# A change to a kernel

A Trainium2 kernel in raw Bass. Each change is traced through the code before it is run; then its result is given, and at the end why.

## The inputs

From the reference program:

~~~python
kernel_name = 'mk_metaformer_d1_conv_nchw512_r4_369be5'
_drawn_inputs = setup_inputs
def setup_inputs(seed: int=0):
    np.random.seed(seed)
    _w = jnp.asarray
    def _rec_inputs():
        import jax
        import jax.numpy as jnp
        _gk = jax.random.key(seed)
        x = -0.000125 + 0.9999 * jax.random.normal(jax.random.fold_in(_gk, 1), (16, 128, 16, 16), jnp.float32)
        return x
    x = _rec_inputs()
    def _L0_conv_setup():
        import jax, jax.numpy as jnp
        import numpy as np
        EPS = 1e-08
        def _compute_W(V, C, eps=EPS):
            W = jnp.eye(C, dtype=V.dtype)
            def step(W, v):
                v = v / (jnp.linalg.norm(v) + eps)
                W = W - 2.0 * jnp.outer(v, v @ W)
                return (W, None)
            W, _ = jax.lax.scan(step, W, V)
            return W
        key = jax.random.key(seed)
        k1, k2 = jax.random.split(key)
        x = jax.random.normal(k1, (16, 128, 16, 16), dtype=jnp.float32)
        V = jax.random.normal(k2, (32, 128), dtype=jnp.float32)
        return {'x': x, 'V': V}
    _L0_conv_all = _L0_conv_setup()
    _L0_conv_in = {k: v for k, v in _L0_conv_all.items() if k in ('V',)}
    del _L0_conv_all
    def _L0_ffn_setup():
        import jax, jax.numpy as jnp
        import numpy as np
        NUM_EXPERTS = 32
        GROUP_SIZE = 4
        NUM_GROUPS = NUM_EXPERTS // GROUP_SIZE
        C_CAP = 1.0
        key = jax.random.key(seed)
        ks = jax.random.split(key, 5)
        B, S, H = (16, 512, 128)
        D_FF = int(H * 4 * (2.0 / 3.0))
        x = jax.random.normal(ks[0], (B, S, H), dtype=jnp.float32)
        W_router = jax.random.normal(ks[1], (H, NUM_EXPERTS), dtype=jnp.float32) * (1.0 / np.sqrt(H))
        b_router = jnp.zeros((NUM_EXPERTS,), dtype=jnp.float32)
        W_up = jax.random.normal(ks[2], (NUM_GROUPS, H, D_FF), dtype=jnp.float32) * (1.0 / np.sqrt(H))
        b_up = jnp.zeros((NUM_GROUPS, D_FF), dtype=jnp.float32)
        W_down = jax.random.normal(ks[3], (NUM_EXPERTS, D_FF, H), dtype=jnp.float32) * (1.0 / np.sqrt(D_FF))
        b_down = jnp.zeros((NUM_EXPERTS, H), dtype=jnp.float32)
        return {'x': x, 'W_router': W_router, 'b_router': b_router, 'W_up': W_up, 'b_up': b_up, 'W_down': W_down, 'b_down': b_down}
    _L0_ffn_all = _L0_ffn_setup()
    _L0_ffn_in = {k: v for k, v in _L0_ffn_all.items() if k in ('W_router', 'b_router', 'W_up', 'b_up', 'W_down', 'b_down')}
    del _L0_ffn_all
    return {'x': x, 'L0_conv_V': _L0_conv_in['V'], 'L0_ffn_W_router': _L0_ffn_in['W_router'], 'L0_ffn_b_router': _L0_ffn_in['b_router'], 'L0_ffn_W_up': _L0_ffn_in['W_up'], 'L0_ffn_b_up': _L0_ffn_in['b_up'], 'L0_ffn_W_down': _L0_ffn_in['W_down'], 'L0_ffn_b_down': _L0_ffn_in['b_down']}
def setup_inputs(seed=0):
    import zlib
    import numpy as np
    out = dict(_drawn_inputs(seed))
    spreads = {'L0_ffn_b_router': (0.0, 0.8), 'L0_ffn_b_up': (0.0, 0.8), 'L0_ffn_b_down': (0.0, 0.765)}
    factors = {}
    for name, (base, spread) in spreads.items():
        noise = np.random.default_rng([zlib.crc32(name.encode()), seed]).standard_normal(out[name].shape)
        drawn = base * np.exp(spread * noise) if base else spread * noise
        out[name] = jnp.asarray(drawn.astype(out[name].dtype))
    for name, factor in factors.items():
        out[name] = (out[name] * factor).astype(out[name].dtype)
    return out
~~~

## The kernel

This version passes the check below. Parts that the changes do not touch are left out, as marked.

~~~python
import numpy as np
from contextlib import ExitStack
import concourse.bass as bass
from concourse import mybir
IMAGES, C, SIDE = 16, 128, 16
PIX = SIDE * SIDE
TOK = IMAGES * PIX
E = 32
K = TOK // E
GROUPS = 8
PER = E // GROUPS
DFF = 341
HH = 32
P = 128
CH = TOK // 512
TPC = 4
TILES = TOK // P
ROW = C + E
FF = [(0, 128), (128, 128), (256, DFF - 256)]
FR = DFF - 256
LEVELS = 5
FLOOR = 2.0 ** -102
LOW_EXP, EXP_ROUNDS, MAN_ROUNDS = -16, 4, 7
ROUNDS = EXP_ROUNDS + MAN_ROUNDS
FULL_EXP_ROUNDS, FULL_MAN_ROUNDS = 7, 23
QUARTERS = P // E
CANDS = 8 * QUARTERS
# ... lines 28 to 39 left out
CH16_COLS = 4 * P
DVE_KEYS = 544
LEAD, CLOSING = 16, 0.8
AHEAD = 16
ACT_KEYS = CH * P - DVE_KEYS
def constants():
    i = np.arange(P)
    a = np.zeros((P, C32_COLS), np.float32)
    a[:, slice(*C32["ident"])] = np.eye(P)
    a[:, slice(*C32["centre"])] = np.eye(P) - 1.0 / P
    a[:HH, slice(*C32["two_eye"])] = 2 * np.eye(HH)
    r = np.arange(HH)
    for l in range(LEVELS):
        m = (r[:, None] >> (l + 1) == r[None, :] >> (l + 1)) & ((r[:, None] >> l & 1) == 0) & ((r[None, :] >> l & 1) == 1)
        a[:HH, C32["merge"][0] + l * HH:C32["merge"][0] + (l + 1) * HH] = m.T
        if l == 0:
            a[:HH, slice(*C32["merge0"])] = m
    a[:, C32["tile_start"][0]] = (i % TILES) * P
    a[:, C32["slot_col"][0]] = i
    b = np.zeros((P, C16_COLS), np.float32)
    b[:, slice(*C16["ident"])] = np.eye(P)
    b[:, slice(*C16["tri"])] = i[:, None] <= i[None, :]
    b[:, slice(*C16["slots"])] = i[None, :]
    h = np.zeros((P, CH16_COLS), np.float16)
    u, e = i // E, i % E
    h[:, 0:P] = e[:, None] == e[None, :]
    h[:, P:2 * P] = (e[:, None] == e[None, :]) & (u[:, None] < u[None, :])
    q, t = i // TILES, i % TILES
    h[:, 2 * P:3 * P] = (q[:, None] == q[None, :]) & (t[:, None] < t[None, :])
    h[:, 3 * P:] = -0.5 * (e[:, None] == e[None, :])
    return a, b.astype(np.float16), h
def metaformer_block(nc, x, V, w_router, b_router, w_up, b_up, w_down, b_down, c32, c16, ch16, out):
    f32, f16, i32 = mybir.dt.float32, mybir.dt.float16, mybir.dt.int32
    ALU, ACT, AX = mybir.AluOpType, mybir.ActivationFunctionType, mybir.AxisListType
    rows = nc.dram_tensor("token_rows", (TOK, ROW), f32, kind="Internal").ap()
    acc = [nc.dram_tensor(f"acc{i}", (TOK, C), f32, kind="Internal").ap() for i in range(2)]
    ctx = ExitStack()
    with ctx:
        def sb(name, shape, dt=f32):
            return ctx.enter_context(nc.sbuf_tensor(name, shape, dt))
        def pb(name, shape, dt=f32):
            return ctx.enter_context(nc.psum_tensor(name, shape, dt))
        def sem(name):
            return ctx.enter_context(nc.semaphore(name))
# ... lines 84 to 86 left out
        def c_(name, n=P):
            return k32[0:n, slice(*C32[name])]
# ... lines 89 to 96 left out
        X = sb("X", [P, CH, 512])
# ... lines 98 to 101 left out
        v_t = sb("v_t", [P, HH])
        v_c = sb("v_c", [HH, C])
        gm = sb("gm", [HH, LEVELS, HH])
# ... lines 105 to 108 left out
        v_vb = sb("v_vb", [HH, C + E])
        t_vb = sb("t_vb", [HH, C + E])
        cb = sb("cb", [P, C + E])
        warm = sb("warm", [1, 2])
        router = sb("router", [P, E])
        router_b = sb("router_b", [P, E])
        stage_w = sb("stage_w", [P, C + 2 * E])
        bn1 = sb("bn1", [P, CH, TPC, 6])
        mv1 = sb("mv1", [P, CH, TPC, 2])
        ve1 = sb("ve1", [P, CH, TPC])
        rs1 = sb("rs1", [P, CH, TPC])
        bn2 = sb("bn2", [P, CH, TPC, 6])
        mv2 = sb("mv2", [P, CH, TPC, 2])
        ve2 = sb("ve2", [P, CH, TPC])
        rs2 = sb("rs2", [P, CH, TPC])
        nb2 = sb("nb2", [P, CH, TPC])
        mhalf = sb("mhalf", [P, TPC])
        x1 = sb("x1", [P, TILES, C])
        xf = sb("xf", [P, TILES, C])
        mx = sb("mx", [P, CH, TPC])
        sm = sb("sm", [P, CH, TPC])
        rsm = sb("rsm", [P, CH, TPC])
        S = sb("S", [P, TILES, E])
# ... lines 132 to 166 left out
        after = sb("after", [P, GROUPS, P], f16)
# ... lines 168 to 181 left out
        xT = xg[:, :, :].rearrange("p e c -> p (e c)")[:, 0:TOK].rearrange("p (g u c) -> p g u c", g=CH, u=TPC)
        lg = act[:, 0, :, :].rearrange("p j n -> p (j n)")[:, 0:CH * P].rearrange("p (g u e) -> p g u e", g=CH, u=TPC)
        pr = act[:, 1, :, :].rearrange("p j n -> p (j n)")[:, 0:CH * P].rearrange("p (g u e) -> p g u e", g=CH, u=TPC)
        y0, y1, ysum, yo = x1, xf, x1, X
        PZ = pb("PZ", [P, 4, 512])
        PT = pb("PT", [P, 2, 512])
        PM = pb("PM", [P, 2, 512])
# ... lines 189 to 192 left out
        s_x = [sem(f"x_loaded{g}") for g in range(CH)]
# ... lines 194 to 196 left out
        s_zero = sem("zero_ready")
        s_set = sem("w_setup_pe")
        s_setv = sem("w_setup_dve")
        s_seta = sem("w_setup_act")
        s_fill = sem("fills_ready")
        s_wst = sem("stage_w_ready")
        s_wones = sem("warm_one_ready")
# ... lines 204 to 220 left out
        s_bias = sem("logits_biased")
# ... lines 222 to 224 left out
        dch = sem("dve_chain")
        ach = sem("act_chain")
        pch = sem("pool_chain")
        s_xt = sem("x_transposed")
        s_xts = sem("x_transposed_in_sbuf")
        s_z = sem("mixed_ready")
        s_st1 = sem("channel_stats_ready")
        s_rs1 = sem("channel_rstd_ready")
        s_x1 = sem("residual_ready")
        s_st2 = sem("token_stats_ready")
        s_rs2 = sem("token_rstd_ready")
        s_xf = sem("normalised_ready")
        s_zfree = sem("mixed_used")
        s_lg = sem("logits_ready")
        s_exp = sem("exp_ready")
# ... lines 240 to 277 left out
        def down_bank(e):
            return (PZ[:, 2, 0:C], PZ[:, 3, 0:C], PM[:, 1, 0:C])[e % 3]
        def b4(t):
            return t.unsqueeze(2).to_broadcast([P, TPC, E])
        def per_chunk(t, g):
            return t[:, g * TPC:(g + 1) * TPC, :]
        @block.sync
        def _(sp):
            sp.dma_start(v_raw[:, :], V).then_inc(s_v, 16)
            sp.dma_start(k32[:, :], c32).then_inc(s_const, 16)
            for g in range(CH):
                sp.dma_start(X[:, g, :].rearrange("p (u n) -> p u n", u=TPC), x_v[g // 2, g % 2]).then_inc(s_x[g], 16)
            sp.dma_start(k16[:, :], c16).then_inc(s_const16, 16)
            sp.dma_start(kh16[:, :], ch16).then_inc(s_const16, 16)
            sp.dma_start(wup[:, :, :], w_up.rearrange("g c f -> c g f")).then_inc(s_wup, 16)
            for j, (f0, fn) in enumerate(FF):
                sp.dma_start(bup[0:fn, j, :], b_up[f0:f0 + fn, :]).then_inc(s_bup, 16)
            for j in range(2):
                sp.dma_start(wdn[:, :, j, :], w_down[:, j * P:(j + 1) * P, :].rearrange("e f c -> f e c")).then_inc(s_wdn, 16)
            sp.dma_start(wdn2[0:FR, :, :], w_down[:, 2 * P:DFF, :].rearrange("e f c -> f e c")).then_inc(s_wdn, 16)
            sp.dma_start(wdn2[FR:FR + 1, :, :], b_down.rearrange("(o e) c -> o e c", o=1)).then_inc(s_wdn, 16)
            sp.wait_ge(s_zero, 1)
            for q in range(4):
                sp.dma_start(acc[1][q * 1024:(q + 1) * 1024, :].rearrange("(p k) c -> p (k c)", p=P), zero[:, :]).then_inc(s_acc1, 16)
            for g in range(CH + 2):
                if g < CH:
                    sp.wait_ge(s_x1, TPC * (g + 1))
                    sp.dma_start(acc_v[0][g], per_chunk(x1, g)).then_inc(s_acc0, 16)
                    sp.wait_ge(s_xf, TPC * (g + 1))
                    sp.dma_start(rows_v[g, :, :, 0:C], per_chunk(xf, g)).then_inc(s_rows_x, 16)
                if g >= 2:
                    sp.wait_ge(s_S, g - 1)
                    sp.dma_start(rows_v[g - 2, :, :, C:ROW], per_chunk(S, g - 2)).then_inc(s_rows_s, 16)
            for i in range(2):
                sp.wait_ge(s_sc[i], 16 * (E // 2))
            for g in range(CH):
                sp.dma_start(per_chunk(y0, g), acc_v[0][g]).then_inc(s_y[g], 16)
                if g == 0:
                    sp.wait_ge(s_rows_x, 16 * CH)
                sp.dma_start(per_chunk(y1, g), acc_v[1][g]).then_inc(s_y[g], 16)
            for g in range(CH):
                sp.wait_ge(s_yo, g + 1)
                sp.dma_start(out_v[g // 2, g % 2], yo[:, g, :].rearrange("p (u n) -> p u n", u=TPC)).then_inc(s_out, 16)
            sp.wait_ge(s_out, 16 * CH)
        @block.gpsimd
        def _(pool):
            nch = [0]
            def link(ins):
                nch[0] += 1
                ins.then_inc(pch, 1)
                pool.wait_ge(pch, nch[0])
            link(nc.gpsimd.memset(mhalf[:, :], -0.5))
            nc.gpsimd.memset(zero[:, :], 0.0).then_inc(s_zero, 1)
            for g in range(CH):
                pool.wait_ge(s_st1, 2 * (g + 1))
                link(nc.gpsimd.tensor_scalar(ve1[:, g, :], mv1[:, g, :, 1], 1e-6, None, ALU.add))
                nc.gpsimd.tensor_tensor(rs1[:, g, :], ve1[:, g, :], mhalf[:, :], ALU.pow).then_inc(s_rs1, 1)
            for g in range(CH + 2):
                if g < CH:
                    pool.wait_ge(s_st2, g + 1)
                    link(nc.gpsimd.tensor_scalar(ve2[:, g, :], mv2[:, g, :, 1], 1e-5, None, ALU.add))
                    link(nc.gpsimd.tensor_tensor(rs2[:, g, :], ve2[:, g, :], mhalf[:, :], ALU.pow))
                    link(nc.gpsimd.tensor_tensor(nb2[:, g, :], mv2[:, g, :, 0], rs2[:, g, :], ALU.mult))
                    nc.gpsimd.tensor_scalar(nb2[:, g, :], nb2[:, g, :], -1.0, None, ALU.mult).then_inc(s_rs2, 1)
                    pool.wait_ge(s_zfree, g + 1)
                    L = lg[:, g, :, :]
                    link(nc.gpsimd.tensor_tensor(L, L, b4(rs2[:, g, :]), ALU.mult))
                    if g == 0:
                        pool.wait_ge(s_router, 32)
                    nc.gpsimd.tensor_tensor(L, L, router_b[:, :].unsqueeze(1).to_broadcast([P, TPC, E]), ALU.add).then_inc(s_bias, 1)
                if g >= 2:
                    pool.wait_ge(s_smr, g - 1)
                    nc.gpsimd.tensor_tensor(per_chunk(S, g - 2), pr[:, g - 2, :, :], b4(rsm[:, g - 2, :]), ALU.mult).then_inc(s_S, 1)
            pool.wait_ge(s_S, CH)
            nc.gpsimd.memset(act[64:P, :, 2, :], 1.0).then_inc(s_fill, 1)
            def gather(e):
                pool.wait_ge(s_idx, e + 1)
                nc.gpsimd.indirect_dma_start(
                    out=xg[:, e, :], out_offset=None, in_=rows[:, :],
                    in_offset=bass.IndirectOffsetOnAxis(ap=idx[:, e:e + 1], axis=0)).then_inc(s_g[e // PER], 16)
            def scatter(e):
                pool.wait_ge(s_eo, e + 1)
                if e >= 2:
                    pool.wait_ge(s_sc[e % 2], 16 * (e // 2))
                nc.gpsimd.indirect_dma_start(
                    out=acc[e % 2][:, :], out_offset=bass.IndirectOffsetOnAxis(ap=idx[:, e:e + 1], axis=0),
                    in_=eo[:, e, :], in_offset=None, compute_op=ALU.add).then_inc(s_sc[e % 2], 16)
            pool.wait_ge(s_rows_x, 16 * CH)
            pool.wait_ge(s_rows_s, 16 * CH)
            pool.wait_ge(s_acc0, 16 * CH)
            pool.wait_ge(s_acc1, 16 * 4)
            gathered = 0
            for e in range(E):
                while gathered < min(E, LEAD + int(CLOSING * e)):
                    gather(gathered)
                    gathered += 1
                scatter(e)
        @block.scalar
        def _(a):
            nch = [0]
            def link(ins):
                nch[0] += 1
                ins.then_inc(ach, 1)
                a.wait_ge(ach, nch[0])
# ... lines 382 to 387 left out
            def copy_x(g):
                a.wait_ge(s_xt, g + 1)
                nc.scalar.activation(xT[:, g, :, :], PT[:, g % 2, :].rearrange("p (u c) -> p u c", u=TPC), ACT.Copy).then_inc(s_xts, 1)
            def normalise(g):
                a.wait_ge(s_rs2, g + 1)
                for u in range(TPC):
                    nc.scalar.activation(xf[:, g * TPC + u, :], x1[:, g * TPC + u, :], ACT.Identity,
                                         bias=nb2[:, g, u:u + 1], scale=rs2[:, g, u:u + 1]).then_inc(s_xf, 1)
            def exps(g):
                a.wait_ge(s_lg, g + 1)
                nc.scalar.activation(pr[:, g, :, :], lg[:, g, :, :], ACT.Exp).then_inc(s_exp, 1)
            for g in range(CH):
                copy_x(g)
            def keys(g):
                a.wait_ge(s_sT, g + 1)
                nc.scalar.activation(key[:, g, :], PM[:, g % 2, 0:P], ACT.Copy, bias=FLOOR).then_inc(s_key, 1)
            for g in range(CH + 3):
                if g < CH:
                    normalise(g)
                if 1 <= g <= CH:
                    exps(g - 1)
                if g >= 3:
                    keys(g - 3)
            a.wait_ge(s_key, CH)
            for j in range(ROUNDS):
                a.wait_ge(s_cand, j + 1)
                with nc.allow_low_precision(reason="a sum of at most ACT_KEYS signs is exact in float16"):
                    nc.scalar.activation(junk_a[:, :], keys2[:, DVE_KEYS:CH * P], ACT.Sign, bias=cand[:, 0:1], scale=-1.0,
                                         accum_out=cnt_a[:, 0:1]).then_inc(s_cnta, 1)
            a.wait_ge(s_selp, 2)
            nc.scalar.activation(selT_v[:, CH // 2:CH, :, :], PT[:, 1, 0:256].bitcast(f16).rearrange("p (g u e) -> p g u e", g=CH // 2, u=TPC),
# ... lines 419 to 442 left out
        def _(v):
            nch = [0]
            def link(ins):
                nch[0] += 1
                ins.then_inc(dch, 1)
                v.wait_ge(dch, nch[0])
            halves = []
            def stats1():
                n = len(halves)
                if n:
                    g, u0, at = halves[-1]
                    v.wait_ge(dch, at)
                    for u in (u0, u0 + 1):
                        ins = nc.vector.bn_aggr(mv1[:, g, u, :], bn1[:, g, u, :])
                    ins.then_inc(s_st1, 1)
                if n < 2 * CH:
                    g, u0 = n // 2, 2 * (n % 2)
                    v.wait_ge(s_xts, g + 1)
                    for u in (u0, u0 + 1):
                        ins = nc.vector.bn_stats(bn1[:, g, u, :], xT[:, g, u, :])
                    nch[0] += 1
                    ins.then_inc(dch, 1)
                    halves.append((g, u0, nch[0]))
            nc.vector.memset(warm[:, 0:1], 1.0).then_inc(s_wones, 1)
            v.wait_ge(s_v, 16)
            nc.vector.scalar_tensor_tensor(v_sq[:, :], v_raw[:, :], 1.0, v_raw[:, :], ALU.mult, ALU.mult, accum_out=v_norm[:, 0:1]).then_inc(s_vsq, 1)
            v.wait_ge(s_const, 16)
            nc.vector.tensor_copy(cb[:, 0:C], centre)
            v.wait_ge(s_set, 1)
            nc.vector.tensor_copy(cb[:, C:C + E], PM[:, 1, 0:E])
            nc.vector.tensor_copy(stage_w[:, C + E:C + 2 * E], PM[:, 1, 0:E]).then_inc(s_setv, 1)
            v.wait_ge(s_seta, 1)
            link(nc.vector.tensor_scalar(v_norm[:, 1:2], v_norm[:, 1:2], 1e-8, None, ALU.add))
            link(nc.vector.reciprocal(v_norm[:, 2:3], v_norm[:, 1:2]))
            nc.vector.tensor_scalar(v_vb[:, 0:C], v_raw[:, :], v_norm[:, 2:3], None, ALU.mult).then_inc(s_setv, 1)
            v.wait_ge(s_set, 2)
            nc.vector.tensor_copy(v_t[:, :], PM[:, 0, 0:HH]).then_inc(s_setv, 1)
            stats1()
            v.wait_ge(s_set, 3)
            link(nc.vector.tensor_tensor(gm[:, :, :], PM[0:HH, 1, 0:HH].unsqueeze(1).to_broadcast([HH, LEVELS, HH]),
                                         c_("merge", HH).rearrange("p (l h) -> p l h", l=LEVELS), ALU.mult))
            link(nc.vector.tensor_tensor(g0[:, :], PM[0:HH, 1, 0:HH], c_("merge0", HH), ALU.mult))
            nc.vector.scalar_tensor_tensor(Tt[:, :], gm[:, 0, :], -4.0, c_("two_eye", HH), ALU.mult, ALU.add)
            nc.vector.scalar_tensor_tensor(Tm[:, :], g0[:, :], -4.0, c_("two_eye", HH), ALU.mult, ALU.add).then_inc(s_setv, 1)
            stats1()
            v.wait_ge(s_set, 4)
            nc.vector.tensor_copy(v_c[:, :], PM[0:HH, 0, 0:C])
            nc.vector.tensor_copy(v_vb[:, C:C + E], PM[0:HH, 0, C:C + E]).then_inc(s_setv, 1)
            for l in range(1, LEVELS):
                stats1()
                v.wait_ge(s_set, 3 + 2 * l)
                nc.vector.tensor_copy(Am[:, :], PM[0:HH, 0, 0:HH]).then_inc(s_setv, 1)
                stats1()
                v.wait_ge(s_set, 4 + 2 * l)
                nc.vector.tensor_tensor(Tm[:, :], Tm[:, :], PM[0:HH, 1, 0:HH], ALU.subtract)
                nc.vector.tensor_tensor(Tt[:, :], Tt[:, :], PM[0:HH, 1, HH:2 * HH], ALU.subtract).then_inc(s_setv, 1)
            n = 2 + 2 * LEVELS
            stats1()
            v.wait_ge(s_set, n + 1)
            nc.vector.tensor_copy(t_vb[:, :], PM[0:HH, 0, 0:C + E]).then_inc(s_setv, 1)
            stats1()
            v.wait_ge(s_set, n + 2)
            nc.vector.tensor_tensor(stage_w[:, 0:C + E], cb[:, :], PM[:, 1, 0:C + E], ALU.subtract).then_inc(s_wst, 1)
            while len(halves) < 2 * CH:
                stats1()
            stats1()
            def zview(g, lo, n):
                return PZ[:, 2 * (g % 2):2 * (g % 2) + 2, 0:2 * (C + 2 * E)].rearrange("p k (w c) -> p k w c", w=2)[:, :, :, lo:lo + n]
            def residual(g):
                v.wait_ge(s_z, g + 1)
                v.wait_ge(s_rs1, g + 1)
                for u in range(TPC):
                    z = PZ[:, 2 * (g % 2) + u // 2, (u % 2) * (C + 2 * E):(u % 2) * (C + 2 * E) + C]
                    nc.vector.scalar_tensor_tensor(x1[:, g * TPC + u, :], z, rs1[:, g, u:u + 1], xT[:, g, u, :],
                                                   ALU.mult, ALU.add).then_inc(s_x1, 1)
            def stats2(g):
                v.wait_ge(s_x1, TPC * (g + 1))
                for u in range(TPC):
                    ins = nc.vector.bn_stats(bn2[:, g, u, :], x1[:, g * TPC + u, :])
                link(ins)
                for u in range(TPC):
                    ins = nc.vector.bn_aggr(mv2[:, g, u, :], bn2[:, g, u, :])
                ins.then_inc(s_st2, 1)
            def b22(t):
                return t.rearrange("p (k w) -> p k w", k=2).unsqueeze(3).to_broadcast([P, 2, 2, E])
            def logits(g):
                L22 = lg[:, g, :, :].rearrange("p (k w) e -> p k w e", k=2)
                ins = nc.vector.tensor_tensor(L22, zview(g, C, E), b22(rs1[:, g, :]), ALU.mult)
                nch[0] += 1
                ins.then_inc(dch, 1)
                return nch[0]
            def logits_sum(g, at):
                L22 = lg[:, g, :, :].rearrange("p (k w) e -> p k w e", k=2)
                v.wait_ge(dch, at)
                nc.vector.tensor_tensor(L22, L22, zview(g, C + E, E), ALU.add).then_inc(s_zfree, 1)
            def less_max(g):
                v.wait_ge(s_bias, g + 1)
                link(nc.vector.tensor_reduce(mx[:, g, :], lg[:, g, :, :], AX.X, ALU.max))
                nc.vector.tensor_tensor(lg[:, g, :, :], lg[:, g, :, :], b4(mx[:, g, :]), ALU.subtract).then_inc(s_lg, 1)
            def softmax_scale(g):
                v.wait_ge(s_exp, g + 1)
                link(nc.vector.tensor_reduce(sm[:, g, :], pr[:, g, :, :], AX.X, ALU.add))
                nc.vector.reciprocal(rsm[:, g, :], sm[:, g, :]).then_inc(s_smr, 1)
            for g in range(CH + 2):
                if g < CH:
                    residual(g)
                    at = logits(g)
                    stats2(g)
                    logits_sum(g, at)
                if 1 <= g <= CH:
                    less_max(g - 1)
                if 2 <= g <= CH + 1:
                    softmax_scale(g - 2)
            v.wait_ge(s_key, CH)
            nc.vector.memset(cand[:, :], 2.0 ** (LOW_EXP + 2 ** (EXP_ROUNDS - 1))).then_inc(s_cand, 1)
            REACHED = float(K - 2 * ACT_KEYS)
            for j in range(ROUNDS):
                v.wait_ge(s_cand, j + 1)
                nc.vector.tensor_scalar(junk[:, :], keys2[:, 0:DVE_KEYS], cand[:, 0:1], None, ALU.is_ge, ALU.add, accum_out=cnt[:, 0:1]).then_inc(s_cnt, 1)
                v.wait_ge(s_sum, j + 1)
                if j < EXP_ROUNDS:
# ... lines 564 to 616 left out
                def full_link(ins, i=0, each=0):
                    nfull[0] += 1
                    ins.then_inc(s_full, 1)
                    v.wait_ge(s_full, i * each + nfull[0])
                def full_count(n):
                    nc.vector.tensor_scalar(gt[:, :], keys2, above[:, 0:1], None, ALU.is_ge, ALU.add, accum_out=cnt[:, 0:1]).then_inc(s_fcnt, 1)
                    v.wait_ge(s_fsum, n)
# ... lines 624 to 659 left out
            def one_hot(g):
                link(nc.vector.tensor_scalar(after[:, g, :], slots16, base[:, g:g + 1], None, ALU.is_ge))
                nc.vector.scalar_tensor_tensor(onehot[:, g, :], slots16, bend[:, g:g + 1], after[:, g, :], ALU.is_lt, ALU.mult).then_inc(s_oh, 1)
            def token_number(e):
                if e >= E:
                    return
                v.wait_ge(s_find, e + 1)
                link(nc.vector.tensor_scalar(junk2[:, :], PZ[:, e % 2, 0:P], c_("slot_col"), None, ALU.is_le, ALU.add,
                                             accum_out=below[:, e:e + 1]))
                nc.vector.tensor_tensor(idx[:, e:e + 1], below[:, e:e + 1], PZ[:, e % 2, P:P + 1], ALU.add).then_inc(s_idx, 1)
                if e % PER == PER - 1 and e // PER + 2 < GROUPS:
                    one_hot(e // PER + 2)
# ... lines 672 to 675 left out
            for e in range(E):
                v.wait_ge(s_dn, e + 1)
                nc.vector.tensor_scalar(eo[:, e, :], down_bank(e), xg[:, e, C + e:C + e + 1], None, ALU.mult).then_inc(s_eo, 1)
                token_number(e + AHEAD)
            for g in range(CH):
                v.wait_ge(s_y[g], 32)
                nc.vector.tensor_tensor(per_chunk(ysum, g), per_chunk(y0, g), per_chunk(y1, g), ALU.add).then_inc(s_ys, 1)
        @block.tensor
        def _(pe):
            mm = nc.tensor.matmul
            half = [0]
            def x_transpose():
                g, u0 = half[0] // 2, 2 * (half[0] % 2)
                half[0] += 1
                if g == CH:
                    return
                if u0 == 0:
                    pe.wait_ge(s_x[g], 16)
                    if g >= 2:
                        pe.wait_ge(s_xts, g - 1)
                for u in (u0, u0 + 1):
                    ins = nc.tensor.transpose(PT[:, g % 2, u * P:(u + 1) * P], X[:, g, u * P:(u + 1) * P], ident)
                if u0:
                    ins.then_inc(s_xt, 1)
            pe.wait_ge(s_const, 16)
            pe.wait_ge(s_router, 32)
            v_n = v_vb[:, 0:C]
            mm(PM[:, 1, 0:E], centre, router[:, :], start=True, stop=True).then_inc(s_set, 1)
            x_transpose()
            x_transpose()
            pe.wait_ge(s_setv, 2)
            nc.tensor.transpose(PM[:, 0, 0:HH], v_n, c_("ident", HH)[:, 0:HH]).then_inc(s_set, 1)
            pe.wait_ge(s_setv, 3)
            mm(PM[0:HH, 1, 0:HH], v_t[:, :], v_t[:, :], start=True, stop=True).then_inc(s_set, 1)
            x_transpose()
            mm(PM[0:HH, 0, 0:C + E], v_t[:, :], cb[:, :], start=True, stop=True).then_inc(s_set, 1)
            x_transpose()
            pe.wait_ge(s_setv, 5)
            for l in range(1, LEVELS):
                mm(PM[0:HH, 0, 0:HH], gm[:, l, :], Tm[:, :], start=True, stop=True).then_inc(s_set, 1)
                x_transpose()
                pe.wait_ge(s_setv, 4 + 2 * l)
                mm(PM[0:HH, 1, 0:HH], Tt[:, :], Am[:, :], start=True, stop=True)
                mm(PM[0:HH, 1, HH:2 * HH], Am[:, :], Tt[:, :], start=True, stop=True).then_inc(s_set, 1)
                x_transpose()
                pe.wait_ge(s_setv, 5 + 2 * l)
            n = 3 + 2 * LEVELS
            mm(PM[0:HH, 0, 0:C + E], Tt[:, :], v_vb[:, :], start=True, stop=True).then_inc(s_set, 1)
            x_transpose()
            pe.wait_ge(s_setv, n + 1)
            mm(PM[:, 1, 0:C + E], v_c[:, :], t_vb[:, :], start=True, stop=True).then_inc(s_set, 1)
            while half[0] < 2 * CH:
                x_transpose()
            def keys_transpose(g):
                pe.wait_ge(s_S, g + 1)
                if g >= 2:
                    pe.wait_ge(s_key, g - 1)
                nc.tensor.transpose(PM[:, g % 2, 0:P], per_chunk(S, g).rearrange("p u e -> p (u e)"), ident).then_inc(s_sT, 1)
            pe.wait_ge(s_wst, 1)
            for g in range(CH + 3):
                if g < CH:
                    if g >= 2:
                        pe.wait_ge(s_zfree, g - 1)
                    W_ = C + 2 * E
                    for u in range(TPC):
                        ins = mm(PZ[:, 2 * (g % 2) + u // 2, (u % 2) * W_:(u % 2 + 1) * W_], X[:, g, u * P:(u + 1) * P], stage_w[:, :],
                                 start=True, stop=True)
                    ins.then_inc(s_z, 1)
                if g >= 3:
                    keys_transpose(g - 3)
            pe.wait_ge(s_key, CH)
            pe.wait_ge(s_const16, 32)
            for j in range(ROUNDS):
                pe.wait_ge(s_cnt, j + 1)
                mm(PM[:, 0, 0:1], same_expert, cnt[:, 0:1], start=True, stop=False)
                pe.wait_ge(s_cnta, j + 1)
                mm(PM[:, 0, 0:1], half_same_expert, cnt_a[:, 0:1], start=False, stop=True).then_inc(s_sum, 1)
            pe.wait_ge(s_top8, 1)
            nc.tensor.transpose(PT[0:8, 0, 0:P], top8[:, :], ident).then_inc(s_top8t, 1)
# ... lines 755 to 793 left out
            def find(e):
                if e >= E:
                    return
                g, q = e // PER, e % PER
                pe.wait_ge(s_oh, g + 1)
                if e == 0:
                    pe.wait_ge(s_cuma, GROUPS // 2)
                if e >= 2:
                    pe.wait_ge(s_idx, e - 1)
                r = slice(q * TILES, (q + 1) * TILES)
                mm(PZ[:, e % 2, 0:P + 1], onehot[r, g, :], cum[r, g, 0:P + 1], start=True, stop=True).then_inc(s_find, 1)
            for e in range(AHEAD - PER):
                find(e)
            def gathered_transpose(g):
                pe.wait_ge(s_g[g], 16 * PER)
                if g >= 1:
                    pe.wait_ge(s_gTs, g)
                for q in range(PER):
                    ins = nc.tensor.transpose(PT[:, 0, q * P:(q + 1) * P], xg[:, g * PER + q, 0:C], ident)
                ins.then_inc(s_gT, 1)
            def up(g):
                pe.wait_ge(s_gTs, g + 1)
                for j, (f0, fn) in enumerate(FF):
                    n = 3 * g + j
                    if n >= 2:
                        pe.wait_ge(s_act, n - 1)
                    dst = PT[0:fn, 1, :] if n % 2 == 0 else PM[0:fn, 0, :]
                    mm(dst, wup[:, g, f0:f0 + fn], xgT[:, g % 2, :], start=True, stop=True).then_inc(s_up, 1)
            def down(g):
                pe.wait_ge(s_act, 3 * (g + 1))
                for q in range(PER):
                    e = g * PER + q
                    if e >= 3:
                        pe.wait_ge(s_eo, e - 2)
                    for j in range(3):
                        w = wdn[:, e, j, :] if j < 2 else wdn2[:, e, :]
                        k = P if j < 2 else FR + 1
                        ins = mm(down_bank(e), act[0:k, g % 2, j, q * P:(q + 1) * P], w, start=(j == 0), stop=(j == 2))
                    ins.then_inc(s_dn, 1)
                    find(e + AHEAD)
# ... lines 834 to 852 left out
_INS = ["x", "L0_conv_V", "L0_ffn_W_router", "L0_ffn_b_router", "L0_ffn_W_up", "L0_ffn_b_up", "L0_ffn_W_down", "L0_ffn_b_down"]
def kernel(**inputs):
# ... lines 855 to 861 left out
    args = [nc.dram_tensor(f"in_{n}", a.shape, mybir.dt.from_np(a.dtype), kind="ExternalInput").ap() for n, a in arrays.items()]
    out = nc.dram_tensor("out_0", (IMAGES, C, PIX), mybir.dt.float32, kind="ExternalOutput").ap()
# ... lines 864 to 867 left out
~~~

## The check

Each version is built for the chip and then run in the instruction-level simulator with its race detector on. The run must end, and the outputs must be finite and agree with the reference within bounds. A version can fail by a data race, a semaphore race, a deadlock, NaN or inf, wrong values, a read of memory that it has not written, or a refusal by the build. The simulator fills memory that was never written with NaN and refuses most reads of bytes that still belong to an earlier tile. The race detector takes semaphore waits and drains, with what follows from them, as order. Queue order serves between TensorE's matmuls and transposes, except in the row-tile case below; on another engine it does not order a compute instruction's write after an earlier compute instruction's read, whatever the distance. It also counts as data races, when nothing orders them, two engines on one PSUM bank and 32-partition quadrant, reads included; two matmuls from different row tiles of one tiling mode into one bank and quadrant; and two Pool instructions in which different Q7 cores both read or both write the same 16 partitions, the cores being counted from each operand's start partition. A wait on an engine's compute instruction covers its earlier compute instructions. Most reads of SBUF or PSUM bytes last written under another tensor's name are refused, padding included.

## Change 1, to the kernel above

~~~diff
--- before.py
+++ after.py
@@ -40,6 +40,8 @@
 CH16_COLS = 4 * P
 DVE_KEYS = 544
 LEAD, CLOSING = 16, 0.8
+XAHEAD = 4
+KEYS_LAG = 5
 AHEAD = 16
 ACT_KEYS = CH * P - DVE_KEYS
 def constants():
@@ -121,11 +123,12 @@
         mv2 = sb("mv2", [P, CH, TPC, 2])
         ve2 = sb("ve2", [P, CH, TPC])
         rs2 = sb("rs2", [P, CH, TPC])
+        mneg = sb("mneg", [P, CH, TPC])
         nb2 = sb("nb2", [P, CH, TPC])
         mhalf = sb("mhalf", [P, TPC])
         x1 = sb("x1", [P, TILES, C])
         xf = sb("xf", [P, TILES, C])
-        mx = sb("mx", [P, CH, TPC])
+        mn = sb("mn", [P, CH, TPC])
         sm = sb("sm", [P, CH, TPC])
         rsm = sb("rsm", [P, CH, TPC])
         S = sb("S", [P, TILES, E])
@@ -197,6 +200,7 @@
         s_zero = sem("zero_ready")
         s_set = sem("w_setup_pe")
         s_setv = sem("w_setup_dve")
+        s_vc = sem("v_products_ready")
         s_seta = sem("w_setup_act")
         s_fill = sem("fills_ready")
         s_wst = sem("stage_w_ready")
@@ -328,23 +332,25 @@
                 pool.wait_ge(pch, nch[0])
             link(nc.gpsimd.memset(mhalf[:, :], -0.5))
             nc.gpsimd.memset(zero[:, :], 0.0).then_inc(s_zero, 1)
-            for g in range(CH):
-                pool.wait_ge(s_st1, 2 * (g + 1))
+            def channel_rstd(g):
+                pool.wait_ge(s_st1, TPC * (g + 1))
                 link(nc.gpsimd.tensor_scalar(ve1[:, g, :], mv1[:, g, :, 1], 1e-6, None, ALU.add))
                 nc.gpsimd.tensor_tensor(rs1[:, g, :], ve1[:, g, :], mhalf[:, :], ALU.pow).then_inc(s_rs1, 1)
+            for g in range(XAHEAD):
+                channel_rstd(g)
             for g in range(CH + 2):
                 if g < CH:
                     pool.wait_ge(s_st2, g + 1)
-                    link(nc.gpsimd.tensor_scalar(ve2[:, g, :], mv2[:, g, :, 1], 1e-5, None, ALU.add))
                     link(nc.gpsimd.tensor_tensor(rs2[:, g, :], ve2[:, g, :], mhalf[:, :], ALU.pow))
-                    link(nc.gpsimd.tensor_tensor(nb2[:, g, :], mv2[:, g, :, 0], rs2[:, g, :], ALU.mult))
-                    nc.gpsimd.tensor_scalar(nb2[:, g, :], nb2[:, g, :], -1.0, None, ALU.mult).then_inc(s_rs2, 1)
+                    nc.gpsimd.tensor_tensor(nb2[:, g, :], mneg[:, g, :], rs2[:, g, :], ALU.mult).then_inc(s_rs2, 1)
                     pool.wait_ge(s_zfree, g + 1)
                     L = lg[:, g, :, :]
                     link(nc.gpsimd.tensor_tensor(L, L, b4(rs2[:, g, :]), ALU.mult))
                     if g == 0:
                         pool.wait_ge(s_router, 32)
-                    nc.gpsimd.tensor_tensor(L, L, router_b[:, :].unsqueeze(1).to_broadcast([P, TPC, E]), ALU.add).then_inc(s_bias, 1)
+                    nc.gpsimd.tensor_tensor(L, L, router_b[:, :].unsqueeze(1).to_broadcast([P, TPC, E]), ALU.subtract).then_inc(s_bias, 1)
+                if 2 <= g < 2 + CH - XAHEAD:
+                    channel_rstd(XAHEAD - 2 + g)
                 if g >= 2:
                     pool.wait_ge(s_smr, g - 1)
                     nc.gpsimd.tensor_tensor(per_chunk(S, g - 2), pr[:, g - 2, :, :], b4(rsm[:, g - 2, :]), ALU.mult).then_inc(s_S, 1)
@@ -395,19 +401,24 @@
                                          bias=nb2[:, g, u:u + 1], scale=rs2[:, g, u:u + 1]).then_inc(s_xf, 1)
             def exps(g):
                 a.wait_ge(s_lg, g + 1)
-                nc.scalar.activation(pr[:, g, :, :], lg[:, g, :, :], ACT.Exp).then_inc(s_exp, 1)
-            for g in range(CH):
+                for u in range(TPC):
+                    ins = nc.scalar.activation(pr[:, g, u, :], lg[:, g, u, :], ACT.Exp, bias=mn[:, g, u:u + 1], scale=-1.0,
+                                               accum_out=sm[:, g, u:u + 1])
+                ins.then_inc(s_exp, 1)
+            for g in range(XAHEAD):
                 copy_x(g)
             def keys(g):
                 a.wait_ge(s_sT, g + 1)
                 nc.scalar.activation(key[:, g, :], PM[:, g % 2, 0:P], ACT.Copy, bias=FLOOR).then_inc(s_key, 1)
-            for g in range(CH + 3):
+            for g in range(CH + KEYS_LAG):
+                if g + XAHEAD < CH:
+                    copy_x(g + XAHEAD)
+                if 1 <= g <= CH:
+                    exps(g - 1)
                 if g < CH:
                     normalise(g)
-                if 1 <= g <= CH:
-                    exps(g - 1)
-                if g >= 3:
-                    keys(g - 3)
+                if g >= KEYS_LAG:
+                    keys(g - KEYS_LAG)
             a.wait_ge(s_key, CH)
             for j in range(ROUNDS):
                 a.wait_ge(s_cand, j + 1)
@@ -446,72 +457,68 @@
                 nch[0] += 1
                 ins.then_inc(dch, 1)
                 v.wait_ge(dch, nch[0])
-            halves = []
-            def stats1():
-                n = len(halves)
-                if n:
-                    g, u0, at = halves[-1]
-                    v.wait_ge(dch, at)
-                    for u in (u0, u0 + 1):
-                        ins = nc.vector.bn_aggr(mv1[:, g, u, :], bn1[:, g, u, :])
-                    ins.then_inc(s_st1, 1)
-                if n < 2 * CH:
-                    g, u0 = n // 2, 2 * (n % 2)
-                    v.wait_ge(s_xts, g + 1)
-                    for u in (u0, u0 + 1):
-                        ins = nc.vector.bn_stats(bn1[:, g, u, :], xT[:, g, u, :])
-                    nch[0] += 1
-                    ins.then_inc(dch, 1)
-                    halves.append((g, u0, nch[0]))
+            tiles = []
+            def stats1(n=1):
+                for _ in range(n):
+                    t = len(tiles)
+                    if t:
+                        v.wait_ge(dch, tiles[-1])
+                        nc.vector.bn_aggr(mv1[:, (t - 1) // TPC, (t - 1) % TPC, :], bn1[:, (t - 1) // TPC, (t - 1) % TPC, :]).then_inc(s_st1, 1)
+                    if t < TILES:
+                        g, u = t // TPC, t % TPC
+                        if u == 0:
+                            v.wait_ge(s_xts, g + 1)
+                        nc.vector.bn_stats(bn1[:, g, u, :], xT[:, g, u, :]).then_inc(dch, 1)
+                        nch[0] += 1
+                        tiles.append(nch[0])
             nc.vector.memset(warm[:, 0:1], 1.0).then_inc(s_wones, 1)
             v.wait_ge(s_v, 16)
             nc.vector.scalar_tensor_tensor(v_sq[:, :], v_raw[:, :], 1.0, v_raw[:, :], ALU.mult, ALU.mult, accum_out=v_norm[:, 0:1]).then_inc(s_vsq, 1)
             v.wait_ge(s_const, 16)
             nc.vector.tensor_copy(cb[:, 0:C], centre)
             v.wait_ge(s_set, 1)
-            nc.vector.tensor_copy(cb[:, C:C + E], PM[:, 1, 0:E])
-            nc.vector.tensor_copy(stage_w[:, C + E:C + 2 * E], PM[:, 1, 0:E]).then_inc(s_setv, 1)
+            nc.vector.tensor_scalar(cb[:, C:C + E], PM[:, 1, 0:E], -1.0, None, ALU.mult)
+            nc.vector.tensor_scalar(stage_w[:, C + E:C + 2 * E], PM[:, 1, 0:E], -1.0, None, ALU.mult).then_inc(s_setv, 1)
             v.wait_ge(s_seta, 1)
             link(nc.vector.tensor_scalar(v_norm[:, 1:2], v_norm[:, 1:2], 1e-8, None, ALU.add))
             link(nc.vector.reciprocal(v_norm[:, 2:3], v_norm[:, 1:2]))
             nc.vector.tensor_scalar(v_vb[:, 0:C], v_raw[:, :], v_norm[:, 2:3], None, ALU.mult).then_inc(s_setv, 1)
             v.wait_ge(s_set, 2)
             nc.vector.tensor_copy(v_t[:, :], PM[:, 0, 0:HH]).then_inc(s_setv, 1)
-            stats1()
             v.wait_ge(s_set, 3)
-            link(nc.vector.tensor_tensor(gm[:, :, :], PM[0:HH, 1, 0:HH].unsqueeze(1).to_broadcast([HH, LEVELS, HH]),
-                                         c_("merge", HH).rearrange("p (l h) -> p l h", l=LEVELS), ALU.mult))
+            nc.vector.tensor_tensor(gm[:, :, :], PM[0:HH, 1, 0:HH].unsqueeze(1).to_broadcast([HH, LEVELS, HH]),
+                                    c_("merge", HH).rearrange("p (l h) -> p l h", l=LEVELS), ALU.mult)
             link(nc.vector.tensor_tensor(g0[:, :], PM[0:HH, 1, 0:HH], c_("merge0", HH), ALU.mult))
             nc.vector.scalar_tensor_tensor(Tt[:, :], gm[:, 0, :], -4.0, c_("two_eye", HH), ALU.mult, ALU.add)
             nc.vector.scalar_tensor_tensor(Tm[:, :], g0[:, :], -4.0, c_("two_eye", HH), ALU.mult, ALU.add).then_inc(s_setv, 1)
-            stats1()
             v.wait_ge(s_set, 4)
-            nc.vector.tensor_copy(v_c[:, :], PM[0:HH, 0, 0:C])
-            nc.vector.tensor_copy(v_vb[:, C:C + E], PM[0:HH, 0, C:C + E]).then_inc(s_setv, 1)
+            nc.vector.tensor_copy(v_c[:, :], PZ[0:HH, 0, 0:C])
+            nc.vector.tensor_copy(v_vb[:, C:C + E], PZ[0:HH, 0, C:C + E]).then_inc(s_vc, 1)
             for l in range(1, LEVELS):
-                stats1()
+                if l > 2:
+                    stats1()
                 v.wait_ge(s_set, 3 + 2 * l)
                 nc.vector.tensor_copy(Am[:, :], PM[0:HH, 0, 0:HH]).then_inc(s_setv, 1)
-                stats1()
+                if l > 1:
+                    stats1()
                 v.wait_ge(s_set, 4 + 2 * l)
                 nc.vector.tensor_tensor(Tm[:, :], Tm[:, :], PM[0:HH, 1, 0:HH], ALU.subtract)
                 nc.vector.tensor_tensor(Tt[:, :], Tt[:, :], PM[0:HH, 1, HH:2 * HH], ALU.subtract).then_inc(s_setv, 1)
             n = 2 + 2 * LEVELS
-            stats1()
+            stats1(1)
             v.wait_ge(s_set, n + 1)
             nc.vector.tensor_copy(t_vb[:, :], PM[0:HH, 0, 0:C + E]).then_inc(s_setv, 1)
-            stats1()
+            stats1(2)
             v.wait_ge(s_set, n + 2)
             nc.vector.tensor_tensor(stage_w[:, 0:C + E], cb[:, :], PM[:, 1, 0:C + E], ALU.subtract).then_inc(s_wst, 1)
-            while len(halves) < 2 * CH:
-                stats1()
-            stats1()
+            stats1(XAHEAD * TPC - len(tiles))
             def zview(g, lo, n):
                 return PZ[:, 2 * (g % 2):2 * (g % 2) + 2, 0:2 * (C + 2 * E)].rearrange("p k (w c) -> p k w c", w=2)[:, :, :, lo:lo + n]
             def residual(g):
-                v.wait_ge(s_z, g + 1)
                 v.wait_ge(s_rs1, g + 1)
                 for u in range(TPC):
+                    if u % 2 == 0:
+                        v.wait_ge(s_z, 2 * g + u // 2 + 1)
                     z = PZ[:, 2 * (g % 2) + u // 2, (u % 2) * (C + 2 * E):(u % 2) * (C + 2 * E) + C]
                     nc.vector.scalar_tensor_tensor(x1[:, g * TPC + u, :], z, rs1[:, g, u:u + 1], xT[:, g, u, :],
                                                    ALU.mult, ALU.add).then_inc(s_x1, 1)
@@ -519,38 +526,56 @@
                 v.wait_ge(s_x1, TPC * (g + 1))
                 for u in range(TPC):
                     ins = nc.vector.bn_stats(bn2[:, g, u, :], x1[:, g * TPC + u, :])
-                link(ins)
+                nch[0] += 1
+                ins.then_inc(dch, 1)
+                return nch[0]
+            def aggregate(g, at):
+                v.wait_ge(dch, at)
                 for u in range(TPC):
                     ins = nc.vector.bn_aggr(mv2[:, g, u, :], bn2[:, g, u, :])
-                ins.then_inc(s_st2, 1)
+                nch[0] += 1
+                ins.then_inc(dch, 1)
+                return nch[0]
+            def for_rstd(g, at):
+                v.wait_ge(dch, at)
+                nc.vector.tensor_scalar(mneg[:, g, :], mv2[:, g, :, 0], -1.0, None, ALU.mult)
+                nc.vector.tensor_scalar(ve2[:, g, :], mv2[:, g, :, 1], 1e-5, None, ALU.add).then_inc(s_st2, 1)
             def b22(t):
                 return t.rearrange("p (k w) -> p k w", k=2).unsqueeze(3).to_broadcast([P, 2, 2, E])
             def logits(g):
                 L22 = lg[:, g, :, :].rearrange("p (k w) e -> p k w e", k=2)
-                ins = nc.vector.tensor_tensor(L22, zview(g, C, E), b22(rs1[:, g, :]), ALU.mult)
+                nc.vector.tensor_tensor(L22, zview(g, C, E), b22(rs1[:, g, :]), ALU.mult).then_inc(dch, 1)
                 nch[0] += 1
-                ins.then_inc(dch, 1)
                 return nch[0]
             def logits_sum(g, at):
                 L22 = lg[:, g, :, :].rearrange("p (k w) e -> p k w e", k=2)
                 v.wait_ge(dch, at)
                 nc.vector.tensor_tensor(L22, L22, zview(g, C + E, E), ALU.add).then_inc(s_zfree, 1)
-            def less_max(g):
+            def largest(g):
                 v.wait_ge(s_bias, g + 1)
-                link(nc.vector.tensor_reduce(mx[:, g, :], lg[:, g, :, :], AX.X, ALU.max))
-                nc.vector.tensor_tensor(lg[:, g, :, :], lg[:, g, :, :], b4(mx[:, g, :]), ALU.subtract).then_inc(s_lg, 1)
+                nc.vector.tensor_reduce(mn[:, g, :], lg[:, g, :, :], AX.X, ALU.min).then_inc(s_lg, 1)
             def softmax_scale(g):
                 v.wait_ge(s_exp, g + 1)
-                link(nc.vector.tensor_reduce(sm[:, g, :], pr[:, g, :, :], AX.X, ALU.add))
                 nc.vector.reciprocal(rsm[:, g, :], sm[:, g, :]).then_inc(s_smr, 1)
             for g in range(CH + 2):
+                more = 1 <= g <= CH - XAHEAD
                 if g < CH:
                     residual(g)
-                    at = logits(g)
-                    stats2(g)
-                    logits_sum(g, at)
+                    product = logits(g)
+                    stats = stats2(g)
+                    logits_sum(g, product)
                 if 1 <= g <= CH:
-                    less_max(g - 1)
+                    largest(g - 1)
+                if more:
+                    stats1(1)
+                if g < CH:
+                    stats = aggregate(g, stats)
+                if more:
+                    stats1(3)
+                if g == CH - XAHEAD + 1:
+                    stats1()
+                if g < CH:
+                    for_rstd(g, stats)
                 if 2 <= g <= CH + 1:
                     softmax_scale(g - 2)
             v.wait_ge(s_key, CH)
@@ -683,56 +708,52 @@
         @block.tensor
         def _(pe):
             mm = nc.tensor.matmul
-            half = [0]
-            def x_transpose():
-                g, u0 = half[0] // 2, 2 * (half[0] % 2)
-                half[0] += 1
-                if g == CH:
-                    return
-                if u0 == 0:
-                    pe.wait_ge(s_x[g], 16)
-                    if g >= 2:
-                        pe.wait_ge(s_xts, g - 1)
-                for u in (u0, u0 + 1):
+            tiles = [0]
+            def x_transpose(n=1):
+                for _ in range(n):
+                    g, u = tiles[0] // TPC, tiles[0] % TPC
+                    tiles[0] += 1
+                    if u == 0:
+                        pe.wait_ge(s_x[g], 16)
+                        if g >= 2:
+                            pe.wait_ge(s_xts, g - 1)
                     ins = nc.tensor.transpose(PT[:, g % 2, u * P:(u + 1) * P], X[:, g, u * P:(u + 1) * P], ident)
-                if u0:
-                    ins.then_inc(s_xt, 1)
+                    if u == TPC - 1:
+                        ins.then_inc(s_xt, 1)
             pe.wait_ge(s_const, 16)
             pe.wait_ge(s_router, 32)
             v_n = v_vb[:, 0:C]
             mm(PM[:, 1, 0:E], centre, router[:, :], start=True, stop=True).then_inc(s_set, 1)
-            x_transpose()
-            x_transpose()
             pe.wait_ge(s_setv, 2)
             nc.tensor.transpose(PM[:, 0, 0:HH], v_n, c_("ident", HH)[:, 0:HH]).then_inc(s_set, 1)
+            x_transpose(1)
             pe.wait_ge(s_setv, 3)
             mm(PM[0:HH, 1, 0:HH], v_t[:, :], v_t[:, :], start=True, stop=True).then_inc(s_set, 1)
-            x_transpose()
-            mm(PM[0:HH, 0, 0:C + E], v_t[:, :], cb[:, :], start=True, stop=True).then_inc(s_set, 1)
-            x_transpose()
-            pe.wait_ge(s_setv, 5)
+            mm(PZ[0:HH, 0, 0:C + E], v_t[:, :], cb[:, :], start=True, stop=True).then_inc(s_set, 1)
+            x_transpose(1)
             for l in range(1, LEVELS):
+                pe.wait_ge(s_setv, 2 + 2 * l)
                 mm(PM[0:HH, 0, 0:HH], gm[:, l, :], Tm[:, :], start=True, stop=True).then_inc(s_set, 1)
-                x_transpose()
-                pe.wait_ge(s_setv, 4 + 2 * l)
+                x_transpose(1)
+                pe.wait_ge(s_setv, 3 + 2 * l)
                 mm(PM[0:HH, 1, 0:HH], Tt[:, :], Am[:, :], start=True, stop=True)
                 mm(PM[0:HH, 1, HH:2 * HH], Am[:, :], Tt[:, :], start=True, stop=True).then_inc(s_set, 1)
-                x_transpose()
-                pe.wait_ge(s_setv, 5 + 2 * l)
-            n = 3 + 2 * LEVELS
+                x_transpose(1)
+            n = 2 + 2 * LEVELS
+            pe.wait_ge(s_setv, n)
+            pe.wait_ge(s_vc, 1)
             mm(PM[0:HH, 0, 0:C + E], Tt[:, :], v_vb[:, :], start=True, stop=True).then_inc(s_set, 1)
-            x_transpose()
+            x_transpose(1)
             pe.wait_ge(s_setv, n + 1)
             mm(PM[:, 1, 0:C + E], v_c[:, :], t_vb[:, :], start=True, stop=True).then_inc(s_set, 1)
-            while half[0] < 2 * CH:
-                x_transpose()
+            x_transpose(XAHEAD * TPC - tiles[0])
             def keys_transpose(g):
                 pe.wait_ge(s_S, g + 1)
                 if g >= 2:
                     pe.wait_ge(s_key, g - 1)
                 nc.tensor.transpose(PM[:, g % 2, 0:P], per_chunk(S, g).rearrange("p u e -> p (u e)"), ident).then_inc(s_sT, 1)
             pe.wait_ge(s_wst, 1)
-            for g in range(CH + 3):
+            for g in range(CH + KEYS_LAG):
                 if g < CH:
                     if g >= 2:
                         pe.wait_ge(s_zfree, g - 1)
@@ -740,9 +761,12 @@
                     for u in range(TPC):
                         ins = mm(PZ[:, 2 * (g % 2) + u // 2, (u % 2) * W_:(u % 2 + 1) * W_], X[:, g, u * P:(u + 1) * P], stage_w[:, :],
                                  start=True, stop=True)
-                    ins.then_inc(s_z, 1)
-                if g >= 3:
-                    keys_transpose(g - 3)
+                        if u % 2:
+                            ins.then_inc(s_z, 1)
+                if g + XAHEAD < CH:
+                    x_transpose(TPC)
+                if g >= KEYS_LAG:
+                    keys_transpose(g - KEYS_LAG)
             pe.wait_ge(s_key, CH)
             pe.wait_ge(s_const16, 32)
             for j in range(ROUNDS):
~~~

### Trace

1. Hunks in order.
   - Constants: `XAHEAD = 4`, `KEYS_LAG = 5`. `mneg` is added, `mx` becomes `mn`, and semaphore `s_vc` is added.
   - Pool: the `channel_rstd` loop splits into a prologue of XAHEAD calls plus calls inside the chunk loop. Its wait becomes `TPC * (g + 1)` on `s_st1`. `ve2` moves to DVE, `nb2` comes from `mneg`, and the bias is subtracted.
   - ACT: `exps` runs per tile with bias `mn` and `accum_out` `sm`. `copy_x` has 4 calls up front and the rest in the loop. Keys lag by 5.
   - DVE setup: `stats1` goes tile by tile, router parts change sign, `v_c` is read from PZ bank 0, and `s_vc` is incremented.
   - DVE loop: `aggregate`, `for_rstd`, `largest`, interleaved `stats1`, and two `s_z` steps per chunk.
   - PE: transposes go tile by tile, `s_setv` thresholds are shifted, PZ bank 0 is used in setup, and `s_z` is incremented twice per chunk.

2. Setup counts. DVE gives `s_setv` 1 (stage_w), 2 (v_vb), 3 (v_t), 4 (Tm), then 5 and 6 at l=1, up to 11 and 12 at l=4, and 13 for `t_vb`. PE waits `2 + 2 * l` = 4 and `3 + 2 * l` = 5 at l=1, 10 and 11 at l=4, then n=12 and n+1=13. `s_set` is 4 after the PZ matmul, 5 and 6 at l=1, 12 at l=4, and then 13 and 14. DVE's waits of `n + 1` = 13 and `n + 2` = 14 match. Counts agree.

3. Does PE overwrite something DVE still reads in setup? PM bank 0 is rewritten at l=1 after `s_setv` 4, which is past the `v_t` copy. `v_c` now reads PZ bank 0, which PE does not write again until after `pe.wait_ge(s_vc, 1)`. While DVE reads PM bank 1 for `gm`, PE writes only PZ bank 0 and PT. The Trainium skill's PSUM page makes collisions a matter of bank and quadrant, and these banks differ. `gm` lost its own link, but `link` on `g0` follows it and a wait covers earlier instructions, so `Tt` reads a settled `gm`. No race here.

4. Do the signs hold? `cb[:, C:C + E]` and `stage_w[:, C + E:]` are negated, so both logit parts are negated. Scaling by `rs2` and subtracting the bias gives L = -logit. `ALU.min` gives -max, and exp(-L + mn) = exp(logit - max). `accum_out` gives the sum that `tensor_reduce` gave before. `mneg` times `rs2` equals -mean times rstd. The values agree.

5. PE's transposes: 1 + 1 + 8 + 1 = 11 in setup, then `XAHEAD * TPC - tiles[0]` = 5 more, so chunks 0 to 3 are complete and `s_xt` = 4. Chunk 2 waits `s_xts` ≥ 1 and chunk 3 waits ≥ 2. ACT's prologue copies chunks 0 to 3, so these clear. In the loop, PE g=0 transposes chunk 4 (`s_xts` ≥ 3), and ACT's `copy_x(4)` comes first in its g=0 trip. Fine.

6. `s_z`: two increments per chunk, on u=1 and u=3. `residual(0)` waits 1 then 2, and `residual(7)` waits 15 then 16. DVE reads bank 2*(g%2) while PE may write the next bank. The banks are different, so this is ordered well enough.

7. `s_st1`: who supplies each count? One `stats1` step does, for t = `len(tiles)`: `bn_aggr` of tile t-1 with `.then_inc(s_st1, 1)` if t > 0, then `bn_stats` of tile t. Calls in setup: l=1 none, l=2 one, l=3 two, l=4 two, total 5. `stats1(1)` makes 6 and `stats1(2)` makes 8. `stats1(XAHEAD * TPC - len(tiles))` is `stats1(8)`, making 16. After 16 steps, tiles 0 to 15 have `bn_stats`, but only tiles 0 to 14 have `bn_aggr`. So `s_st1` = 15.

8. Who waits for 16? Pool's prologue, `for g in range(XAHEAD): channel_rstd(g)`, waits 4, 8, 12 and then 16. The first three clear and give `s_rs1` = 3. `channel_rstd(3)` stops on `pool.wait_ge(s_st1, TPC * (g + 1))` = 16 with the count at 15. Is this only a delay? The removed code ended with a bare `stats1()` that flushed the last aggregate. The new setup has no such flush, so the sixteenth increment comes from the next `stats1` call.

9. Where is that next call? It is in the DVE chunk loop. At g=0, `more = 1 <= g <= CH - XAHEAD` is false, and `g == CH - XAHEAD + 1` is false as well. DVE runs `residual(0)` (`s_rs1` ≥ 1, met), `logits(0)`, `stats2(0)`, `logits_sum(0)`, `aggregate` and `for_rstd`, and raises `s_st2` to 1.
   At g=1, `residual(1)` needs `s_rs1` ≥ 2, which is met, and `s_z` 3 and 4, which PE gives without any `s_zfree` wait. `logits`, `stats2` and `logits_sum` follow.
   Then `largest(0)` runs `v.wait_ge(s_bias, g + 1)` = 1, and only after it comes `if more: stats1(1)`.

10. Can `s_bias` reach 1? Its only printed increment is on Pool in the `range(CH + 2)` loop, g=0, behind `channel_rstd(3)` on the same in-order stream. Pool waits for DVE's sixteenth aggregate. DVE waits in `largest(0)` for Pool's first bias. The cycle closes whatever the timing:
    - Pool: `s_st1` ≥ 16, held at 15.
    - DVE: `s_bias` ≥ 1, held at 0, with the `bn_aggr` of tile 15 behind it.
    
    The left-out lines in the DVE block lie before its first printed helper or after this loop, and an increment there cannot intervene: all lines between setup and loop are in the hunk.

11. The other engines follow. ACT stops at g=0 in `normalise(0)` on `s_rs2` ≥ 1, which Pool has not reached. PE passes g=0 and g=1. At g=2 it finds `s_zfree` ≥ 1, issues its matmuls, transposes chunk 6 with `s_xts` 5 met, and at g=3 finds `s_zfree` = 2. It then needs `s_xts` ≥ 6 for chunk 7, which ACT cannot give while it stands in `normalise(0)`. All four compute engines stop. SP stops on `s_xf`.

12. Does any other fault come before the stop? `mneg` and `ve2` are written by DVE after `v.wait_ge(dch, at)` and would be read by Pool only after `s_st2`. Each `bn_aggr` in `stats1` waits for its `bn_stats` through `tiles[-1]`. `xT` reads wait `s_xts`. `mneg` adds 128 bytes per partition. `tensor_scalar` on DVE from PM writes SBUF in fp32, which is legal. Nothing here fails earlier.

13. Weighing: the counts of setup, `s_z` and the transposes agree, and the sign change is consistent. The pipelined `stats1` leaves `s_st1` one short of what Pool's fourth `channel_rstd` needs, and DVE would supply it only behind a wait on Pool. The cycle holds on every schedule, so the forecast is a deadlock early in the chunk loop.

Verdict before the run: it deadlocks (chance of passing: 3 in 100).

### Result

The version deadlocked.

~~~text
DeadlockException: Deadlock detected!
simulate(): machine quiescent with 70 timeline(s) still parked — deadlock:
  core 0 I-1754: parked on SemWait { wait: SyncWait { sync_type: semaphore, id: 148, ant_name: Some("x_transposed_in_sbuf"), wait_mode: sem_ge_imm, wait_value: Some(6), wait_reg: None }, receive_overhead_ns: 29 }
  core 0 I-179: parked on SemWait { wait: SyncWait { sync_type: semaphore, id: 150, ant_name: Some("channel_stats_ready"), wait_mode: sem_ge_imm, wait_value: Some(16), wait_reg: None }, receive_overhead_ns: 35 }
[cut]
~~~

## Trying a fix

Steps 7 to 10 of the trace find this fault. The parked wait for `channel_stats_ready` at 16 is Pool's in `channel_rstd(3)`; the one for `x_transposed_in_sbuf` at 6 is PE's before chunk 7, the follower in step 11. The message is cut there. The repair moves that Pool call behind the first bias.

~~~diff
--- before.py
+++ after.py
@@ -337,5 +337,5 @@
                 link(nc.gpsimd.tensor_scalar(ve1[:, g, :], mv1[:, g, :, 1], 1e-6, None, ALU.add))
                 nc.gpsimd.tensor_tensor(rs1[:, g, :], ve1[:, g, :], mhalf[:, :], ALU.pow).then_inc(s_rs1, 1)
-            for g in range(XAHEAD):
+            for g in range(XAHEAD - 1):
                 channel_rstd(g)
             for g in range(CH + 2):
@@ -350,5 +350,5 @@
                         pool.wait_ge(s_router, 32)
                     nc.gpsimd.tensor_tensor(L, L, router_b[:, :].unsqueeze(1).to_broadcast([P, TPC, E]), ALU.subtract).then_inc(s_bias, 1)
-                if 2 <= g < 2 + CH - XAHEAD:
+                if 1 <= g < 2 + CH - XAHEAD:
                     channel_rstd(XAHEAD - 2 + g)
                 if g >= 2:
~~~

Pool now needs counts 4, 8 and 12 before its loop, and 16, 20, 24, 28 and 32 at trips 1 to 5. DVE supplies each in the same trip, after a `largest` whose bias Pool gave one trip earlier. `residual(3)` needs the fourth `s_rs1`, which Pool gives at trip 1, so no new cycle shows. Each chunk still gets one call. The remaining risk is a race or wrong value later on, since the first run stopped early. Chance of passing: 88 in 100.

The patched version passed the check.

The pass confirms that Pool can leave its prologue at 12 and take the sixteenth aggregate inside the loop; the patched version was not run on a chip. It cures the cycle and adds no wait. `channel_rstd(3)` gives up its place in the prologue and now follows two bias steps, so `residual(3)` depends on trip 1. Aggregating tile 15 at the end of DVE's setup is another place to mend.

## Why change 1 failed

The rule is that a wait has to be met by an increment that its own engine's later work does not hold up. `stats1` aggregates a tile only on the following call, so a prologue of 16 steps leaves one aggregate owing. Before the change, all chunks were taken in setup, and the closing bare `stats1()` flushed the last aggregate before DVE waited for any bias.

On a chip (not run) the same waits could never be met on any timing, so it would hang too; the Trainium skill's page on debugging hangs names unsatisfiable semaphore waits as a usual cause.

The trace in hindsight. The forecast of a deadlock was right. Step 7 decided it by counting, and steps 8 to 10, which hold, closed the cycle through `s_bias`. Step 11 also foresaw where the tensor engine would park. Step 10 touched on left-out lines but rested on the printed stretch from setup to the loop. The deadlocked run did not reach the final values, so it did not test the negated logits of step 4; the patched version passed with those lines and the setup banks of step 3 unchanged. No second fault showed.

To carry over. When a software-pipelined step signals an item only on the following call, count its increments at the end of each prologue, and check whether a consumer needs the last one before the producer's next call, and what the producer waits for in between.
